# A change to a kernel

A Trainium2 kernel in Tile. Each change is traced through the code before it is run; then its result is given, and at the end why.

## The inputs

The reference program's inputs, by name, type and shape:

~~~text
x: float32 [8, 256, 320]
ctx_2048: float32 [8, 256, 512]
fside_S_0: float32 [256]
L0_xattn_Wq: float32 [320, 320]
L0_xattn_Wk: float32 [320, 512]
L0_xattn_Wv: float32 [320, 512]
L0_xattn_Wk_ip: float32 [320, 512]
L0_xattn_Wv_ip: float32 [320, 512]
L0_xattn_Wo: float32 [320, 320]
L0_xattn_bo: float32 [320]
L1_xattn_W_q: float32 [320, 320]
L1_xattn_W_k: float32 [512, 320]
L1_xattn_W_v: float32 [512, 320]
L1_xattn_W_k_ip: float32 [512, 320]
L1_xattn_W_v_ip: float32 [512, 320]
L1_xattn_W_out: float32 [320, 320]
L1_xattn_b_out: float32 [320]
~~~

## The kernel

This version passes the check below.

~~~python
from contextlib import ExitStack
import concourse.bass as bass
import concourse.tile as tile
from concourse import mybir
from concourse.masks import make_identity
from concourse._compat import with_exitstack
F32 = mybir.dt.float32
AF = mybir.ActivationFunctionType
ALU = mybir.AluOpType
AX = mybir.AxisListType
P = 128
B, S, C = 8, 256, 320
T, E = 256, 512
H, D = 20, 16
NE = E // P
CH = (0, 128, 192)
NC = len(CH)
QUADS = [(m, [8 * m + 2 * j + i for j in range(4)], i) for m in range(2) for i in range(2)]
QUADS += [(2, [16, 18, 17, 19], 2)]
NQ = len(QUADS)
NH = S // P
NPAIR = H // 2
HP = P // 2
QP = P // 4
TXT0 = 77
TXT1 = 252
NIP = T - TXT1
TC1 = TXT1 // 2
SCALE = 0.25
SEM_SCALE = 0.5
EPS2 = 1e-24
WV = D + NIP
W1 = WV + TC1
W2 = WV + TXT1
SHIFT = NQ + 1
@with_exitstack
def kernel_body(
    ctx: ExitStack,
    tc: tile.TileContext,
    x: bass.AP,
    xT: bass.AP,
    enc: bass.AP,
    encT: bass.AP,
    mask: bass.AP,
    WqT: bass.AP,
    WkT: bass.AP,
    WvT: bass.AP,
    WkipT: bass.AP,
    WvipT: bass.AP,
    WoT: bass.AP,
    bo: bass.AP,
    Wq1: bass.AP,
    Wk1: bass.AP,
    Wv1: bass.AP,
    Wkip1: bass.AP,
    Wvip1: bass.AP,
    Wo1: bass.AP,
    bo1: bass.AP,
    out: bass.AP,
):
    nc = tc.nc
    ET = mybir.EngineType
    ctx.enter_context(
        tc.manual_schedule(engines={ET.PE, ET.DVE, ET.Activation, ET.Pool})
    )
    const = ctx.enter_context(tc.tile_pool(name="const", bufs=1))
    io = ctx.enter_context(tc.tile_pool(name="io", bufs=2))
    bp = ctx.enter_context(tc.tile_pool(name="bp", bufs=2))
    work = ctx.enter_context(tc.tile_pool(name="work", bufs=3))
    small = ctx.enter_context(tc.tile_pool(name="small", bufs=2))
    PS = bass.MemoryType.PSUM
    ps_sc = ctx.enter_context(tc.tile_pool(name="ps_sc", bufs=1, space=PS))
    ps_mm = ctx.enter_context(tc.tile_pool(name="ps_mm", bufs=2, space=PS))
    ps_y = ctx.enter_context(tc.tile_pool(name="ps_y", bufs=2, space=PS))
    def mm_tile(name):
        return ps_mm.tile([P, 512], F32, tag="mm", name=name)
    def bc(ap, shape):
        return ap.to_broadcast(shape)
    def twice(*ts):
        for t in ts:
            nc.gpsimd.tensor_copy(t[:, :, C:], t[:, :, C - HP : C])
    def new_c(name, again=0):
        t = const.tile([P, NC, C + again], F32, tag=name, name=name)
        nc.gpsimd.memset(t[0:64, 2, :], 0.0)
        return t
    def new_e(name, pool=const, tag=None, again=0):
        return pool.tile([P, NE, C + again], F32, tag=tag or name, name=name)
    def load_c(t, w, eng):
        eng.dma_start(out=t[:, 0:2, 0:C], in_=w[0:256, :].rearrange("(m p) c -> p m c", p=P))
        eng.dma_start(out=t[64:128, 2, 0:C], in_=w[256:320, :])
    def load_e(t, w, eng):
        n = min(C, t.shape[2])
        eng.dma_start(out=t[:, :, 0:n], in_=w[:, 0:n].rearrange("(k p) c -> p k c", p=P))
    def load_tail(t, w, eng):
        eng.dma_start(
            out=t[:, :, C:], in_=w[:, C - HP :].rearrange("(k p) c -> p k c", p=P)
        )
    def load_xT(b, eng):
        t = io.tile([P, NC, S], F32, tag="xT", name=f"xT_{b}", bufs=1)
        eng.dma_start(out=t[:, 0:2, :], in_=xT[b, 0:256, :].rearrange("(m p) s -> p m s", p=P))
        eng.dma_start(out=t[:, 2, :], in_=xT[b, CH[2] :, :])
        bat[b]["xT"] = t
    def load_encT(b, eng):
        t = io.tile([P, NE, T], F32, tag="encT", name=f"encT_{b}")
        eng.dma_start(out=t, in_=encT[b].rearrange("(k p) t -> p k t", p=P))
        bat[b]["encT"] = t
    def load_resid(b):
        r = bat[b]
        r["x"] = io.tile([P, NH, C], F32, tag="x", name=f"x_{b}", bufs=1)
        nc.sync.dma_start(out=r["x"], in_=x[b].rearrange("(n p) c -> p n c", p=P))
        for half in range(NH):
            nc.gpsimd.tensor_tensor(r["x"][:, half, :], r["x"][:, half, :], bo_b, ALU.add)
    bat = [{} for _ in range(B)]
    load_xT(0, nc.sync)
    load_encT(0, nc.sync)
    wq, wq1 = new_c("wq", HP), new_c("wq1", HP)
    wo, wo1 = new_c("wo"), new_c("wo1")
    wk, wkip = new_e("wk", again=HP), new_e("wkip", again=HP)
    wk1 = const.tile([P, NE, C - HP], F32, tag="wk1", name="wk1")
    wv, wvip, wv1 = new_e("wv"), new_e("wvip"), new_e("wv1", again=NIP)
    wkip1, wvip1 = new_e("wkip1", bp, "gv0", HP), new_e("wvip1", bp, "gv1")
    bo_b = const.tile([P, C], F32, tag="bo_b", name="bo_b")
    bo1_b = const.tile([P, C], F32, tag="bo1_b", name="bo1_b")
    load_c(wq, WqT, nc.scalar)
    load_e(wk, WkT, nc.scalar)
    load_e(wkip, WkipT, nc.scalar)
    load_tail(wk, Wk1, nc.scalar)
    load_tail(wkip, Wk1, nc.scalar)
    load_e(wv, WvT, nc.scalar)
    load_e(wvip, WvipT, nc.scalar)
    ident = const.tile([P, P], F32, tag="ident", name="ident")
    make_identity(nc, ident)
    def band(t, parts, n, step):
        nc.gpsimd.memset(t, 1.0)
        nc.gpsimd.affine_select(
            out=t, in_=t, compare_op=ALU.is_ge, fill=0.0, base=0,
            pattern=[[-step, n]], channel_multiplier=1,
        )
        nc.gpsimd.affine_select(
            out=t, in_=t, compare_op=ALU.is_ge, fill=0.0, base=step - 1,
            pattern=[[step, n]], channel_multiplier=-1,
        )
    head_m = const.tile([P, 8], F32, tag="head_m", name="head_m")
    band(head_m, P, 8, D)
    quad_m = const.tile([P, 3], F32, tag="quad_m", name="quad_m")
    nc.vector.tensor_reduce(
        quad_m[:, 0:2], head_m.rearrange("p (j i) -> p i j", i=2), AX.X, ALU.add
    )
    nc.vector.tensor_tensor(quad_m[:, 2:3], head_m[:, 0:1], head_m[:, 2:3], ALU.add)
    for j in (5, 7):
        nc.vector.tensor_tensor(quad_m[:, 2:3], quad_m[:, 2:3], head_m[:, j : j + 1], ALU.add)
    tok_m = const.tile([P, 2], F32, tag="tok_m", name="tok_m")
    nc.gpsimd.memset(tok_m, 1.0)
    nc.gpsimd.affine_select(
        out=tok_m[:, 0:1], in_=tok_m[:, 0:1], compare_op=ALU.is_ge, fill=0.0,
        base=TXT0 - 1, pattern=[[0, 1]], channel_multiplier=-1,
    )
    nc.gpsimd.affine_select(
        out=tok_m[:, 1:2], in_=tok_m[:, 1:2], compare_op=ALU.is_ge, fill=0.0,
        base=-TXT0, pattern=[[0, 1]], channel_multiplier=1,
    )
    hn_m = const.tile([H * NIP, H], F32, tag="hn_m", name="hn_m")
    band(hn_m, H * NIP, H, NIP)
    def columns(w, k, m):
        return w[:, k, m * P : (m + 1) * P]
    twice(wq)
    NB = B * NIP
    ipnT = const.tile([P, NE, NB], F32, tag="ipnT", name="ipnT")
    kipA = const.tile([P, NC, NB], F32, tag="kipA", name="kipA")
    vipA = const.tile([NB, C], F32, tag="vipA", name="vipA")
    ip = {}
    def ip_squares(_):
        ip["n"] = work.tile([NB, E], F32, tag="et1", name="ip_n", bufs=2)
        ip["rn"] = small.tile([NB, 1], F32, tag="ip_rn", name="ip_rn", bufs=1)
        nc.vector.tensor_tensor_reduce(
            ip["n"], ip_sb, ip_sb, op0=ALU.mult, op1=ALU.add,
            scale=1.0, scalar=0.0, accum_out=ip["rn"],
        )
        nc.vector.tensor_scalar_max(ip["rn"], ip["rn"], EPS2)
    def ip_norm(_):
        nc.scalar.activation(ip["rn"], ip["rn"], AF.Sqrt)
        nc.vector.reciprocal(ip["rn"], ip["rn"])
        nc.vector.tensor_scalar_mul(ip["n"], ip_sb, ip["rn"])
    def ip_T(_):
        ip["T"] = work.tile([P, NE, NB], F32, tag="aT", name="ipT", bufs=2)
        ps = mm_tile("ps_ipT")
        for i, src in enumerate((ip_sb, ip["n"])):
            for k in range(NE):
                nc.tensor.transpose(
                    ps[:, (i * NE + k) * NB : (i * NE + k + 1) * NB],
                    src[:, k * P : (k + 1) * P],
                    ident[:NB, :NB],
                )
        for i, dst in enumerate((ip["T"], ipnT)):
            nc.vector.tensor_copy(
                dst.rearrange("p k n -> p (k n)"), ps[:, i * NE * NB : (i + 1) * NE * NB]
            )
    def ip_k(m):
        ps = mm_tile(f"ps_kip_{m}")
        for k in range(NE):
            nc.tensor.matmul(
                ps[:, :NB],
                columns(wkip1, k, m),
                ip["T"][:, k, :],
                start=(k == 0),
                stop=(k == NE - 1),
            )
        nc.vector.tensor_copy(kipA[:, m, :], ps[:, :NB])
    def ip_v(_):
        ps = mm_tile("ps_vip")
        project_rows(ps[:NB, :C], lambda k: ip["T"][:, k, :], wvip1)
        nc.vector.tensor_copy(vipA, ps[:NB, :C])
    def project_q(dst, src, w, ms, name):
        ps = mm_tile(f"{name}_{ms[0]}")
        for n, m in enumerate(ms):
            for i in range(NC):
                nc.tensor.matmul(
                    ps[:, n * S : (n + 1) * S],
                    columns(w, i, m),
                    src[:, i, :],
                    start=(i == 0),
                    stop=(i == NC - 1),
                )
        nc.scalar.mul(
            dst[:, ms[0] : ms[-1] + 1, :].rearrange("p m s -> p (m s)"),
            ps[:, : len(ms) * S],
            SCALE,
        )
    def project_k(parts, m, name):
        ps = mm_tile(f"{name}_{m}")
        for w, t0, t1, rhs in parts:
            for k in range(NE):
                nc.tensor.matmul(
                    ps[:, t0:t1],
                    columns(w, k, m),
                    rhs(k),
                    start=(k == 0),
                    stop=(k == NE - 1),
                )
        return ps
    def project_rows(ps, lhsT, w):
        for k in range(NE):
            nc.tensor.matmul(ps, lhsT(k), w[:, k, :], start=(k == 0), stop=(k == NE - 1))
    def transposed(src, dst, name):
        ps = mm_tile(f"{name}_ps")
        for m, c0 in enumerate(CH):
            nc.tensor.transpose(ps[:, m * P : (m + 1) * P], src[:, c0 : c0 + P], ident)
        nc.vector.tensor_copy(dst, ps[:, : NC * P].rearrange("p (m s) -> p m s", m=NC))
    def project_out(aT, w, resid, dst, name):
        ps = mm_tile(f"{name}_o")
        for m in range(NC):
            nc.tensor.matmul(
                ps[:, :C], aT[:, m, :], w[:, m, :], start=(m == 0), stop=(m == NC - 1)
            )
        nc.vector.tensor_tensor(dst, ps[:, :C], resid, ALU.add)
    def attn_T(attn, name):
        aT = work.tile([P, NC, P], F32, tag="aT", name=f"{name}_aT", bufs=2)
        transposed(attn, aT, f"{name}_aT")
        return aT
    def masked_q(qT, u, name):
        m, _, i = QUADS[u]
        qz = work.tile([P, S], F32, tag="qz", name=f"{name}_qz", bufs=2)
        nc.gpsimd.tensor_scalar_mul(qz, qT[:, m, :], quad_m[:, i : i + 1])
        return qz
    def scores(qz, kT, u, name):
        sc = [ps_sc.tile([P, NH, T], F32, tag=f"sc{j}", name=f"{name}_{j}") for j in range(4)]
        for half in range(NH):
            for j in range(4):
                rows = slice(j * QP, (j + 1) * QP)
                nc.tensor.matmul(
                    sc[j][:, half, :],
                    qz[rows, half * P : (half + 1) * P],
                    kT(j)[rows, :],
                    start=True,
                    stop=True,
                )
        return sc
    def unit(layer, b, g, sc, home):
        name = f"{layer}_{b}_{g}"
        nmx = (P, 2, NH, 2) if layer == 0 else (P, 2, NH)
        def pairs(pool, shape, tag, bufs):
            return [
                pool.tile(list(shape), F32, tag=tag, name=f"{tag}_{name}_{x}", bufs=bufs)
                for x in range(2)
            ]
        return {
            "b": b,
            "g": g,
            "sc": sc,
            "nmx": pairs(small, nmx, f"nmx{layer}", 4),
            "e": pairs(work, (P, 2, NH, T), f"e{home}", 2 + home),
            "et": pairs(work, (P, 2, 2, NH, P), f"et{home}", 2),
        }
    def transposed_probs(u, j, tn, t0, copy=None):
        x, i = divmod(j, 2)
        ps = u["sc"][j][:tn].rearrange("p n t -> p (n t)")
        v = ps.rearrange("p (c n s) -> p c n s", c=2, n=NH)
        for c in range(2):
            for half in range(NH):
                nc.tensor.transpose(
                    v[:, c, half, :],
                    u["e"][x][:, i, half, t0 + c * tn : t0 + (c + 1) * tn],
                    ident,
                )
        copy = copy or (nc.vector.tensor_copy if j < 3 else nc.scalar.copy)
        copy(u["et"][x][:tn, i].rearrange("p c n s -> p (c n s)"), ps)
    q0 = const.tile([P, NC, S], F32, tag="q0", name="q0")
    k0 = const.tile([P, NC, T], F32, tag="k0", name="k0")
    v0 = [const.tile([P, 2, H, 2, D], F32, tag=f"v0_{i}", name=f"v0_{i}") for i in range(2)]
    for t in v0:
        nc.gpsimd.memset(t[:, 1, :, 0, :], 0.0)
    q1 = const.tile([P, NC, S], F32, tag="q1", name="q1")
    W_K1 = T + TC1 + NIP
    k1 = const.tile([P, 2, W_K1], F32, tag="k1", name="k1")
    k1c = [const.tile([P, W_K1], F32, tag=f"k1c_{i}", name=f"k1c_{i}") for i in range(2)]
    def l0_q(b, ms):
        project_q(q0, bat[b]["xT"], wq, ms, f"q0_{b}")
    kt = const.tile([P, NC, TXT0], F32, tag="kt", name="kt")
    def load_texts(b):
        t = io.tile([P, NE, 2, TXT0], F32, tag="texts", name=f"texts_{b}", bufs=1)
        for i in range(2):
            nc.sync.dma_start(
                out=t[:, :, i, :],
                in_=encT[b + 1 - i].rearrange("(k p) t -> p k t", p=P)[:, :, :TXT0],
            )
        bat[b]["texts"] = t
    def l0_k(b, m):
        encT_b = bat[b]["encT"]
        two, kept = b >= 2 and b % 2 == 0, b >= 2 and b % 2 == 1
        ip = lambda k: encT_b[:, k, TXT0:T]
        if two:
            t0 = TXT0
            text = bat[b]["texts"]
            parts = [
                (wk, 0, 2 * TXT0, lambda k: text[:, k, :, :].rearrange("p i t -> p (i t)")),
                (wkip, 2 * TXT0, TXT0 + T, ip),
            ]
        elif kept:
            t0 = -TXT0
            parts = [(wkip, 0, T - TXT0, ip)]
        else:
            t0 = 0
            parts = [(wk, 0, TXT0, lambda k: encT_b[:, k, :TXT0]), (wkip, TXT0, T, ip)]
        ps = project_k(parts, m, f"k0_{b}")
        first = TXT0 if kept else 0
        low, high, kc = slice(0, HP), slice(HP, P), k1c[b % 2]
        if m < 2:
            nc.scalar.copy(k0[:, m, first:T], ps[:, t0 + first : t0 + T])
            if kept:
                nc.gpsimd.tensor_copy(k0[:, m, :TXT0], kt[:, m, :])
        else:
            for rows in (low, high):
                nc.scalar.copy(k0[rows, m, first:T], ps[low, t0 + first : t0 + T])
                if kept:
                    nc.scalar.copy(k0[rows, m, :TXT0], kt[low, m, :])
            for rows in (low, high):
                nc.scalar.copy(kc[rows, NIP + first : T], ps[high, t0 + first : t0 + TXT1])
                if kept:
                    nc.scalar.copy(kc[rows, NIP : NIP + TXT0], kt[high, m, :])
        if two:
            nc.scalar.copy(kt[:, m, :], ps[:, :TXT0])
    def l0_v(b, i):
        ps = mm_tile(f"v0_{b}_{i}")
        cols = slice(0, P) if i < 2 else slice(P, T)
        project_rows(ps[:, :C], lambda k: bat[b]["encT"][:, k, cols], wv if i == 0 else wvip)
        v = ps[:, :C].rearrange("p (h d) -> p h d", d=D)
        if i < 2:
            nc.scalar.mul(v0[b % 2][:, 0, :, i, :], v, tok_m[:, i : i + 1])
        else:
            nc.scalar.copy(v0[b % 2][:, 1, :, 1, :], v)
    SPAN0 = ((0, TXT0), (TXT0, T))
    def l0_begin(b, g):
        u = unit(0, b, g, scores(qz[0], lambda j: k0[:, QUADS[g][0], :], g, f"sc0_{b}_{g}"), 0)
        u["den"] = small.tile([P, NH, 4, 2], F32, tag="den0", name=f"den0_{b}_{g}")
        return u
    def l0_max(u, x):
        for j in range(2):
            for a, (t0, t1) in enumerate(SPAN0):
                nc.vector.tensor_reduce(
                    u["nmx"][x][:, j, :, a],
                    u["sc"][2 * x + j][:, :, t0:t1],
                    AX.X,
                    ALU.max,
                    negate=True,
                )
    def l0_exp(u, x):
        for j in range(2):
            for half in range(NH):
                for a, (t0, t1) in enumerate(SPAN0):
                    nc.scalar.activation(
                        u["e"][x][:, j, half, t0:t1],
                        u["sc"][2 * x + j][:, half, t0:t1],
                        AF.Exp,
                        bias=u["nmx"][x][:, j, half, a : a + 1],
                        accum_out=u["den"][:, half, 2 * x + j, a : a + 1],
                    )
    def l0_transposed(u, j):
        transposed_probs(u, j, P, 0)
    def l0_values(u):
        name = f"{u['b']}_{u['g']}"
        o = ps_y.tile([P, S], F32, tag="y", name=f"oT_{name}")
        heads = QUADS[u["g"]][1]
        for c in range(2):
            for j, h in enumerate(heads):
                nc.tensor.matmul(
                    o[j * QP : (j + 1) * QP, :],
                    v0[u["b"] % 2][:, c, h, :, :].rearrange("p a d -> p (a d)"),
                    u["et"][j // 2][:, j % 2, c, :, :].rearrange("p n s -> p (n s)"),
                    start=(c == 0),
                    stop=(c == 1),
                )
        u["rden"] = small.tile([P, NH, 4, 2], F32, tag="rden0", name=f"rden0_{name}")
        nc.vector.reciprocal(u["rden"], u["den"])
        u["o"] = work.tile([P, S], F32, tag="oT", name=f"oT_sb_{name}", bufs=1)
        nc.scalar.copy(u["o"], o)
    def l0_attn(u):
        r = bat[u["b"]]
        m, _, i = QUADS[u["g"]]
        name = f"{u['b']}_{u['g']}"
        if u["g"] == 0:
            r["attn"] = work.tile([P, NH, C], F32, tag="attn0", name=f"attn0_{name}", bufs=1)
        ps = ps_y.tile([P, S], F32, tag="y", name=f"o0_{name}")
        for half in range(NH):
            nc.tensor.transpose(
                ps[:, half * P : (half + 1) * P], u["o"][:, half * P : (half + 1) * P], ident
            )
        rden = u["rden"]
        o = work.tile([P, NH, 4, 2, D], F32, tag="o0", name=f"o0_sb_{name}", bufs=1)
        nc.vector.tensor_tensor(
            o.rearrange("p n j a d -> p (n j a) d"),
            ps.rearrange("p (x d) -> p x d", d=D),
            bc(rden.rearrange("p n j a -> p (n j a)").unsqueeze(2), [P, NH * 8, D]),
            ALU.mult,
        )
        for half in range(NH):
            at = r["attn"][:, half, m * P : min(m * P + P, C)].rearrange(
                "p (j i d) -> p i j d", i=2, d=D
            )
            nc.gpsimd.tensor_tensor(
                at[:, i] if m < 2 else at,
                o[:, half, :, 0, :] if m < 2 else o[:, half, :, 0, :].rearrange("p (i j) d -> p i j d", i=2),
                o[:, half, :, 1, :] if m < 2 else o[:, half, :, 1, :].rearrange("p (i j) d -> p i j d", i=2),
                ALU.add,
            )
    def l0_attn_T(b, half):
        r = bat[b]
        r["aT", half] = attn_T(r["attn"][:, half, :], f"p0_{b}_{half}")
    def l0_out(b, half):
        r = bat[b]
        if half == 0:
            r["x1"] = bp.tile([P, NH, C], F32, tag="x1", name=f"x1_{b}")
        project_out(
            r["aT", half], wo, r["x"][:, half, :], r["x1"][:, half, :], f"p0_{b}_{half}"
        )
    def l1_kip(b, m, k):
        for c0 in (0, T + TC1):
            nc.gpsimd.tensor_copy(k[:, c0 : c0 + NIP], kipA[:, m, b * NIP : (b + 1) * NIP])
    def l1_k(b, m):
        encT_b = bat[b]["encT"]
        ps = project_k([(wk1, 0, TXT1, lambda k: encT_b[:, k, :TXT1])], m, f"k1_{b}")
        nc.scalar.copy(k1[:, m, NIP:T], ps[:, :TXT1])
        nc.scalar.copy(k1[:, m, T : T + TC1], ps[:, :TC1])
        l1_kip(b, m, k1[:, m, :])
        if m == 0:
            kc = k1c[b % 2]
            nc.gpsimd.tensor_copy(kc[:, T : T + TC1], kc[:, NIP : NIP + TC1])
            l1_kip(b, 2, kc)
    def l1_ip(b):
        nc.gpsimd.tensor_copy(wv1[:, :, C:], ipnT[:, :, b * NIP : (b + 1) * NIP])
    def l1_gram(b, c):
        r = bat[b]
        encT_b = r["encT"]
        if c == 0:
            r["gv"] = [
                bp.tile([TC1, NPAIR, w + 2 * WV], F32, tag=f"gv{i}", name=f"gv{i}_{b}")
                for i, w in enumerate((3 * TC1, TC1))
            ]
        gv = r["gv"][c]
        ps = mm_tile(f"g{c}_{b}")
        n = TXT1 - c * TC1
        for k in range(NE):
            nc.tensor.matmul(
                ps[:TC1, :n],
                encT_b[:, k, c * TC1 : (c + 1) * TC1],
                encT_b[:, k, c * TC1 : TXT1],
                start=(k == 0),
                stop=(k == NE - 1),
            )
        blocks = ((TC1, 2.0), (0, 1.0), (TC1, 2.0)) if c == 0 else ((0, 1.0),)
        for i, (t0, f) in enumerate(blocks):
            nc.scalar.mul(
                gv[:, 0, WV + i * TC1 : WV + (i + 1) * TC1], ps[:TC1, t0 : t0 + TC1], f
            )
        n = len(blocks) * TC1
        nc.gpsimd.tensor_copy(
            gv[:, 1:, WV : WV + n],
            bc(gv[:, 0, WV : WV + n].unsqueeze(1), [TC1, NPAIR - 1, n]),
        )
    def l1_v(b, c):
        r = bat[b]
        encT_b, gv = r["encT"], r["gv"][c]
        ps = mm_tile(f"v1_{b}_{c}")
        project_rows(
            ps[:TC1, : C + NIP], lambda k: encT_b[:, k, c * TC1 : (c + 1) * TC1], wv1
        )
        v = ps[:TC1, :C].rearrange("p (g a d) -> p g a d", a=2, d=D)
        for a, c0 in enumerate((0, gv.shape[2] - WV)):
            nc.scalar.copy(gv[:, :, c0 : c0 + D], v[:, :, a, :])
            nc.scalar.copy(
                gv[:, :, c0 + D : c0 + WV],
                bc(ps[:TC1, C : C + NIP].unsqueeze(1), [TC1, NPAIR, NIP]),
            )
    def l1_image(b):
        r = bat[b]
        rows = work.tile([H * NIP, C], F32, tag="attn1", name=f"vip_rows_{b}", bufs=3)
        for n in range(NIP):
            nc.sync.dma_start(
                out=rows[n : H * NIP : NIP, :],
                in_=bc(vipA[b * NIP + n : b * NIP + n + 1, :].unsqueeze(1), [1, H, C]),
            )
        r["vip"] = bp.tile([H * NIP, H, D], F32, tag="vip", name=f"vip_{b}", bufs=1)
        nc.gpsimd.tensor_tensor(
            r["vip"],
            rows.rearrange("p (h d) -> p h d", d=D),
            bc(hn_m.unsqueeze(2), [H * NIP, H, D]),
            ALU.mult,
        )
    def l1_xT(b):
        r = bat[b]
        r["x1T"] = io.tile([P, NC, S], F32, tag="xT", name=f"x1T_{b}", bufs=1)
        for half in range(NH):
            cols = slice(half * P, (half + 1) * P)
            transposed(r["x1"][:, half, :], r["x1T"][:, :, cols], f"x1T_{b}_{half}")
        for half in range(NH):
            nc.gpsimd.tensor_tensor(r["x1"][:, half, :], r["x1"][:, half, :], bo1_b, ALU.add)
    def l1_q(b, ms):
        project_q(q1, bat[b]["x1T"], wq1, ms, f"q1_{b}")
    def is_odd(u):
        return [QUADS[u][1][2 * x] % 2 for x in range(2)]
    def l1_begin(b, g, home):
        r = bat[b]
        if g == 0:
            r["den1"] = small.tile([P, NH, H], F32, tag="den1", name=f"den1_{b}")
            r["n2"] = small.tile([P, NH, H], F32, tag="n2", name=f"n2_{b}")
            r["num1"] = bp.tile([P, NH, H, WV], F32, tag="num1", name=f"num1_{b}")
            r["aip"] = bp.tile([P, NH, H, NIP], F32, tag="aip", name=f"aip_{b}")
        odd = is_odd(g)
        m = QUADS[g][0]
        k = k1[:, m, :] if m < 2 else k1c[b % 2]
        keys = (k[:, W_K1 - T :], k[:, :T])
        u = unit(1, b, g, scores(qz[1], lambda j: keys[odd[j // 2]], g, f"sc1_{b}_{g}"), home)
        u["t0"] = [NIP * o for o in odd]
        return u
    def l1_image_scores(u, x, j, copy):
        h, sc = QUADS[u["g"]][1][2 * x + j], u["sc"][2 * x + j]
        ip = 0 if u["t0"][x] else TXT1
        copy(bat[u["b"]]["aip"][:, :, h, :], sc[:, :, ip : ip + NIP])
    def l1_max(u, x, image=True):
        t0 = u["t0"][x]
        for j in range(2):
            nc.vector.tensor_reduce(
                u["nmx"][x][:, j, :],
                u["sc"][2 * x + j][:, :, t0 : t0 + TXT1],
                AX.X,
                ALU.max,
                negate=True,
            )
            if image:
                l1_image_scores(u, x, j, nc.vector.tensor_copy)
    def l1_exp(u, x):
        t0 = u["t0"][x]
        for j in range(2):
            h = QUADS[u["g"]][1][2 * x + j]
            for half in range(NH):
                nc.scalar.activation(
                    u["e"][x][:, j, half, t0 : t0 + TXT1],
                    u["sc"][2 * x + j][:, half, t0 : t0 + TXT1],
                    AF.Exp,
                    bias=u["nmx"][x][:, j, half : half + 1],
                    accum_out=bat[u["b"]]["den1"][:, half, h : h + 1],
                )
    def l1_transposed(u, j, copy=None):
        transposed_probs(u, j, TC1, u["t0"][j // 2], copy)
    def l1_values(u, j, halves=range(NH), copy=nc.vector.tensor_copy):
        r = bat[u["b"]]
        h = QUADS[u["g"]][1][j]
        g, odd = divmod(h, 2)
        et, gv, t0 = u["et"][j // 2][:TC1, j % 2], r["gv"], u["t0"][j // 2]
        full, part, into = slice(0, W2), slice(0, W1), slice(0, W1)
        v0, g0 = 0, WV
        if odd:
            full, part, into = slice(W1, W1 + W2), slice(WV, WV + W1), slice(TC1, W2)
            v0, g0 = TXT1, 0
        for half in halves:
            y = ps_y.tile([P, W2], F32, tag="y", name=f"y_{u['b']}_{half}_{h}")
            nc.tensor.matmul(
                y, et[:, 1 - odd, half, :], gv[0][:, g, full], start=True, stop=False
            )
            nc.tensor.matmul(
                y[:, into], et[:, odd, half, :], gv[1][:, g, part], start=False, stop=True
            )
            e = u["e"][j // 2][:, j % 2, half, t0 : t0 + TXT1]
            nc.vector.tensor_tensor_reduce(
                e, y[:, g0 : g0 + TXT1], e, op0=ALU.mult, op1=ALU.add,
                scale=1.0, scalar=0.0, accum_out=r["n2"][:, half, h : h + 1],
            )
            copy(r["num1"][:, half, h, :], y[:, v0 : v0 + WV])
    ALL = slice(0, H)
    def by_head(r, name, b):
        if name not in r:
            r[name] = small.tile([P, NH, H], F32, tag=name, name=f"{name}_{b}", bufs=1)
        return r[name]
    def by_n(t):
        n = t.shape[2]
        return bc(t.unsqueeze(3), [P, NH, n, NIP])
    def l1_den(b, hs=ALL):
        r = bat[b]
        den = r["den1"][:, :, hs]
        nc.vector.reciprocal(by_head(r, "rden1", b)[:, :, hs], den)
        nc.vector.tensor_tensor(by_head(r, "nrm", b)[:, :, hs], den, den, ALU.mult)
    def l1_norm(b, hs=ALL):
        r = bat[b]
        n2 = r["n2"][:, :, hs]
        nrm = by_head(r, "nrm", b)[:, :, hs]
        nc.vector.scalar_tensor_tensor(nrm, nrm, EPS2, n2, ALU.mult, ALU.max)
        nc.scalar.activation(nrm, nrm, AF.Sqrt, scale=1.0 / SEM_SCALE**2)
        one = small.tile([P, 1], F32, tag="one", name=f"one_{b}", bufs=1)
        nc.scalar.activation(one, msk[:, 0:1], AF.Exp)
    def l1_fused(b, hs=ALL, eng=nc.gpsimd):
        r = bat[b]
        nrm = r["nrm"][:, :, hs]
        nc.vector.reciprocal(nrm, nrm)
        if "fus" not in r:
            r["fus"] = small.tile([P, NH, H, NIP], F32, tag="fus", name=f"fus_{b}", bufs=1)
        fus = r["fus"][:, :, hs, :]
        eng.tensor_tensor(fus, r["num1"][:, :, hs, D:], by_n(nrm), ALU.mult)
        eng.tensor_tensor(fus, fus, r["aip"][:, :, hs, :], ALU.add)
    def l1_fused_exp(b, hs=ALL, eng=nc.gpsimd):
        r = bat[b]
        fus, mx = r["fus"][:, :, hs, :], by_head(r, "mx", b)[:, :, hs]
        nc.vector.tensor_reduce(mx, fus, AX.X, ALU.max)
        eng.tensor_tensor(fus, fus, by_n(mx), ALU.subtract)
        f2 = fus.rearrange("p n h k -> p n (h k)")
        nc.scalar.activation(f2, f2, AF.Exp)
    def l1_probs(b, hs=ALL, eng=nc.gpsimd):
        r = bat[b]
        fus, g = r["fus"][:, :, hs, :], by_head(r, "gip", b)
        nc.vector.tensor_reduce(g[:, :, hs], fus, AX.X, ALU.add)
        nc.vector.reciprocal(g[:, :, hs], g[:, :, hs])
        for half in range(NH):
            eng.tensor_scalar_mul(g[:, half, hs], g[:, half, hs], msk[:, half : half + 1])
        eng.tensor_tensor(fus, fus, by_n(g[:, :, hs]), ALU.mult)
    def l1_text(b, hs=ALL):
        r = bat[b]
        if "attn1" not in r:
            r["attn1"] = [
                work.tile([P, C], F32, tag="attn1", name=f"attn1_{b}_{half}", bufs=3)
                for half in range(NH)
            ]
        for half in range(NH):
            nc.gpsimd.tensor_tensor(
                r["attn1"][half].rearrange("p (h d) -> p h d", d=D)[:, hs, :],
                r["num1"][:, half, hs, 0:D],
                bc(r["rden1"][:, half, hs].unsqueeze(2), [P, hs.stop - hs.start, D]),
                ALU.mult,
            )
    def l1_probs_T(b, hs=ALL, ps=None):
        r = bat[b]
        rows = hs.stop * NIP
        if ps is None:
            ps = mm_tile(f"pT_{b}")
        for half in range(NH):
            nc.tensor.transpose(
                ps[:rows, half * P : (half + 1) * P],
                r["fus"][:, half, : hs.stop, :].rearrange("p h k -> p (h k)"),
                ident,
            )
        if "pT" not in r:
            r["pT"] = small.tile([H * NIP, NH * P], F32, tag="pT", name=f"pT_sb_{b}", bufs=1)
        nc.vector.tensor_copy(r["pT"][:rows], ps[:rows, : NH * P])
    def l1_attn(b):
        r = bat[b]
        o = []
        for half in range(NH):
            o.append(mm_tile(f"ipo_{b}_{half}")[:, :C])
            nc.tensor.matmul(
                o[half],
                r["pT"][:, half * P : (half + 1) * P],
                r["vip"].rearrange("p h d -> p (h d)"),
                start=True,
                stop=True,
            )
        for half in range(NH):
            attn = r["attn1"][half]
            nc.vector.tensor_tensor(attn, attn, o[half], ALU.add)
    def l1_attn_T(b, half):
        r = bat[b]
        r["aT1", half] = attn_T(r["attn1"][half], f"p1_{b}_{half}")
    def l1_out(b, half):
        r = bat[b]
        osb = work.tile([P, C], F32, tag="attn1", name=f"osb_{b}_{half}", bufs=3)
        project_out(r["aT1", half], wo1, r["x1"][:, half, :], osb, f"p1_{b}_{half}")
        nc.sync.dma_start(out=out[b, half * P : (half + 1) * P, :], in_=osb)
    def l1_end(b, u):
        r = bat[b]
        first, last = slice(0, 16), slice(16, H)
        def tile(j, name):
            return ps_sc.tile([P, NH * S], F32, tag=f"sc{j}", name=f"end_{name}")
        def values(j, half):
            l1_values(u, j, (half,), nc.scalar.copy)
        def chunk(t, m):
            return t[:, CH[m] : CH[m] + P]
        def text(ps, ms):
            for i, m in enumerate(ms):
                for half in range(NH):
                    c0 = i * S + half * P
                    nc.tensor.matmul(
                        ps[:, c0 : c0 + P], chunk(r["attn1"][half], m), ident,
                        start=i == half == 0, stop=False,
                    )
        def image(ps, ms, hs):
            rows = hs.stop * NIP
            vip = r["vip"].rearrange("p h d -> p (h d)")[:rows]
            for i, m in enumerate(ms):
                nc.tensor.matmul(
                    ps[:, i * S : (i + 1) * S], chunk(vip, m), r["pT"][:rows],
                    start=False, stop=m == ms[-1],
                )
        def keep(ps, ms):
            n = len(ms)
            v = ps[:, : n * S].rearrange("p (m n s) -> p m n s", m=n, n=NH)
            for half, copy in enumerate((nc.vector.tensor_copy, nc.scalar.copy)):
                copy(aT[half][:, ms[0] : ms[0] + n, :], v[:, :, half, :])
        def project(half, m):
            nc.tensor.matmul(
                o[half][:, :C], aT[half][:, m, :], wo1[:, m, :], start=(m == 0), stop=(m == 2)
            )
        aT = [
            work.tile([P, NC, P], F32, tag="aT", name=f"end_aT_{half}", bufs=2)
            for half in range(NH)
        ]
        o = [tile(2 + half, f"o_{half}") for half in range(NH)]
        l1_den(b)
        l1_norm(b, first)
        values(0, 0)
        l1_text(b, first)
        values(0, 1)
        l1_fused(b, first)
        values(1, 0)
        values(1, 1)
        l1_fused_exp(b, first)
        sums = tile(0, "aT")
        text(sums, (0, 1))
        values(2, 0)
        values(2, 1)
        l1_probs(b, first)
        values(3, 0)
        values(3, 1)
        l1_norm(b, last)
        l1_text(b, last)
        l1_probs_T(b, first, tile(1, "pT"))
        l1_fused(b, last, nc.vector)
        l1_fused_exp(b, last, nc.vector)
        image(sums, (0, 1), first)
        keep(sums, (0, 1))
        sums = mm_tile("end_aT2")
        text(sums, (2,))
        l1_probs(b, last, nc.vector)
        project(0, 0)
        project(0, 1)
        project(1, 0)
        l1_probs_T(b, last, tile(1, "pT2"))
        project(1, 1)
        image(sums, (2,), last)
        keep(sums, (2,))
        for half, eng in enumerate((nc.sync, nc.scalar)):
            project(half, 2)
            osb = work.tile([P, C], F32, tag="attn1", name=f"osb_{b}_{half}", bufs=3)
            nc.vector.tensor_tensor(osb, o[half][:, :C], r["x1"][:, half, :], ALU.add)
            eng.dma_start(out=out[b, half * P : (half + 1) * P, :], in_=osb)
    msk = const.tile([P, NH], F32, tag="msk", name="msk")
    ip_sb = bp.tile([NB, E], F32, tag="num1", name="ip_sb")
    def load_late():
        load_e(wk1, Wk1, nc.gpsimd)
        load_e(wkip1, Wkip1, nc.gpsimd)
        load_e(wvip1, Wvip1, nc.gpsimd)
        for b in range(B):
            nc.gpsimd.dma_start(out=ip_sb[b * NIP : (b + 1) * NIP, :], in_=enc[b, TXT1:T, :])
        nc.gpsimd.dma_start(out=bo_b, in_=bo.partition_broadcast(P))
        load_e(wv1, Wv1, nc.gpsimd)
        load_c(wo, WoT, nc.gpsimd)
        load_c(wq1, Wq1, nc.gpsimd)
        load_c(wo1, Wo1, nc.gpsimd)
        nc.gpsimd.dma_start(out=bo1_b, in_=bo1.partition_broadcast(P))
        nc.gpsimd.dma_start(
            out=msk, in_=mask.rearrange("(n p) -> p n", p=P), allow_slow_non_contiguous=True
        )
    def fillers(n, place):
        b, s = divmod(n, NQ)
        ahead, now, last, old = b + 1, b, b - 1, b - 2
        plan = {
            (0, 0): [(l0_v, now, 2)],
            (0, 1): [(l0_q, now, (2,))],
            (0, 2): [(l0_attn_T, last, 0), (l1_image, old)],
            (0, 3): [(l0_attn_T, last, 1), (l0_out, last, 0), (l0_out, last, 1)],
            (0, 4): [(l1_k, last, 0)],
            (0, 5): [(l1_xT, last)],
            (0, 6): [(l1_q, last, (0, 1))],
            (1, 0): [(l0_k, now, 1)],
            (1, 1): [(l1_q, last, (2,))],
            (1, 4): [(l1_k, last, 1)],
            (1, 5): [(l1_ip, now), (l1_gram, now, 0)],
            (2, 0): [(l1_v, now, 0)],
            (2, 1): [(l1_gram, now, 1), (l1_den, old), (l1_norm, old)],
            (2, 2): [(l0_k, now, 2)],
            (2, 4): [(l0_v, ahead, 0), (l1_fused, old)],
            (2, 6): [(l1_fused_exp, old)],
            (3, 0): [(l1_v, now, 1)],
            (3, 3): [(l1_probs, old)],
            (3, 4): [(l0_q, ahead, (0, 1))],
            (3, 5): [(l1_probs_T, old), (l1_text, old), (l0_v, ahead, 1)],
            (4, 0): [(l0_k, ahead, 0)],
            (4, 1): [(l1_attn, old)],
            (4, 2): [(l1_attn_T, old, 0)],
            (4, 3): [(l1_attn_T, old, 1)],
            (4, 4): [(l1_out, old, 0)],
            (4, 5): [(l1_out, old, 1)],
        }
        if n <= NQ + 2:
            plan = (
                {
                    0: [(l0_v, 0, 0), (l0_v, 0, 1)],
                    1: [(l0_v, 0, 2)],
                },
                {
                    0: [(l0_k, 0, 1)],
                    1: [(l0_k, 0, 2)],
                    2: [(l0_q, 0, (2,))],
                },
                {
                    0: [(l1_gram, 0, 0), (l0_v, 1, 0)],
                    1: [(l0_k, 1, 0), (ip_squares, 0)],
                    2: [(ip_norm, 0)],
                },
                {
                    0: [(l0_v, 1, 1), (l0_q, 1, (0, 1))],
                    1: [(ip_T, 0), (l0_v, 1, 2)],
                    2: [(ip_v, 0)],
                },
                {
                    0: [(l1_ip, 0), (l1_v, 0, 0), (l1_v, 0, 1)],
                    1: [(ip_k, 0), (l1_gram, 0, 1)],
                    2: [(ip_k, 1)],
                },
                {
                    0: [(l0_k, 1, 1), (ip_k, 2), (l0_q, 1, (2,))],
                    1: [(l1_k, 0, 0)],
                    2: [(l0_attn_T, 0, 0), (l0_attn_T, 0, 1), (l0_out, 0, 0), (l0_out, 0, 1)],
                    5: [(l1_xT, 0)],
                    6: [(l1_q, 0, (0, 1))],
                },
                {
                    0: [(l1_k, 0, 1)],
                    1: [(l1_q, 0, (2,))],
                    2: [(l0_k, 1, 2)],
                    4: [(l1_ip, 1), (l1_gram, 1, 0)],
                    5: [(l1_gram, 1, 1)],
                },
                {
                    0: [(l1_v, 1, 0)],
                    4: [(l0_v, 2, 0)],
                },
            )[n]
            plan = {(s, at): f for at, f in plan.items()}
        for f, at, *args in plan.get((s, place), ()):
            if 0 <= at < B:
                f(at, *args)
    N0 = B * NQ
    def queries(layer, n):
        n -= SHIFT * layer
        if not 0 <= n < N0:
            return None
        b, g = divmod(n, NQ)
        return masked_q((q0, q1)[layer], g, f"sc{layer}_{b}_{g}")
    def part(f, u, *args):
        if u is not None:
            f(u, *args)
    def begin1(n):
        if qz[1] is None:
            return None
        return l1_begin(*divmod(n - SHIFT, NQ), 1 if n < N0 else n % 2)
    def both_layers(n, u, v1):
        u0 = l0_begin(*divmod(n, NQ))
        for pair in range(2):
            l0_max(u0, pair)
        l0_exp(u0, 0)
        late = n > NQ and n % NQ == 3
        if late:
            l0_exp(u0, 1)
        fillers(n, 0)
        if not late:
            l0_exp(u0, 1)
        part(l1_values, v1, 0, (0,))
        l0_transposed(u0, 0)
        part(l1_values, v1, 0, (1,))
        l0_transposed(u0, 1)
        part(l0_attn, u)
        fillers(n, 1)
        part(l1_values, v1, 1, (0,))
        l0_transposed(u0, 2)
        part(l1_values, v1, 1, (1,))
        l0_transposed(u0, 3)
        fillers(n, 2)
        part(l1_values, v1, 2)
        qz[1] = queries(1, n)
        qz[0] = queries(0, n + 1)
        fillers(n, 3)
        u1 = begin1(n)
        for pair in range(2):
            part(l1_max, u1, pair)
        part(l1_exp, u1, 0)
        fillers(n, 4)
        part(l1_exp, u1, 1)
        part(l1_values, v1, 3, (0,))
        part(l1_transposed, u1, 0)
        part(l1_transposed, u1, 1)
        fillers(n, 5)
        part(l1_values, v1, 3, (1,))
        part(l1_transposed, u1, 2)
        part(l1_transposed, u1, 3)
        fillers(n, 6)
        l0_values(u0)
        return u0, u1
    def layer_1(n, u, v1):
        fillers(n, 0)
        fillers(n, 1)
        part(l0_attn, u)
        u1 = begin1(n)
        if (n + 1 - SHIFT) % NQ:
            qz[1] = queries(1, n + 1)
        for pair in range(2):
            l1_max(u1, pair, False)
            l1_values(v1, pair, (0,), nc.scalar.copy)
            l1_exp(u1, pair)
            l1_values(v1, pair, (1,))
            fillers(n, 2 + pair)
        for head in range(4):
            l1_image_scores(u1, head // 2, head % 2, nc.scalar.copy)
        fillers(n, 4)
        part(l1_values, v1, 2)
        for head in range(4):
            if head == 2:
                fillers(n, 5)
            part(l1_transposed, u1, head, nc.scalar.copy)
        part(l1_values, v1, 3)
        fillers(n, 6)
        return None, u1
    l0_q(0, (0, 1))
    l0_k(0, 0)
    qz = [queries(0, 0), None]
    before = (None, None)
    for n in range(N0 + SHIFT):
        b, s = divmod(n, NQ)
        if s == 1 and 0 < b < B:
            load_resid(b)
        if s == (2 if b else 1) and b + 1 < B:
            load_encT(b + 1, nc.sync if b else nc.scalar)
        if s == 3 and b % 2 and b + 1 < B:
            load_texts(b + 1)
        if s == (3 if b else 2) and b + 1 < B:
            load_xT(b + 1, nc.sync if b else nc.scalar)
        before = (both_layers if n < N0 else layer_1)(n, *before)
        if n + 1 == N0 or n >= N0 and (n + 1 - SHIFT) % NQ == 0:
            qz[1] = queries(1, n + 1)
        if n == 0:
            load_late()
            twice(wkip1, wq1)
            load_resid(0)
    l1_end(B - 1, before[1])
_OUTS = [((B, S, C), "float32")]
def kernel(**inputs):
    import numpy as _np
    import concourse.bacc as _bacc
    import concourse.tile as _tile
    from concourse import mybir as _mybir
    from concourse.bass_utils import run_bass_kernel_spmd as _run
    def get(name):
        return _np.asarray(inputs[name])
    x, enc = get("x"), get("ctx_2048")
    given = {
        "x": x,
        "xT": x.transpose(0, 2, 1),
        "enc": enc,
        "encT": enc.transpose(0, 2, 1),
        "mask": get("fside_S_0"),
        "WqT": get("L0_xattn_Wq").T,
        "WkT": get("L0_xattn_Wk").T,
        "WvT": get("L0_xattn_Wv").T,
        "WkipT": get("L0_xattn_Wk_ip").T,
        "WvipT": get("L0_xattn_Wv_ip").T,
        "WoT": get("L0_xattn_Wo").T,
        "bo": get("L0_xattn_bo"),
        "Wq1": get("L1_xattn_W_q"),
        "Wk1": get("L1_xattn_W_k"),
        "Wv1": get("L1_xattn_W_v"),
        "Wkip1": get("L1_xattn_W_k_ip"),
        "Wvip1": get("L1_xattn_W_v_ip"),
        "Wo1": get("L1_xattn_W_out"),
        "bo1": get("L1_xattn_b_out"),
    }
    nc = _bacc.Bacc("TRN2", target_bir_lowering=False, num_devices=1)
    arrays, args = {}, []
    for name, a in given.items():
        a = _np.ascontiguousarray(a)
        arrays[f"in_{name}_dram"] = a
        args.append(
            nc.dram_tensor(
                f"in_{name}_dram", a.shape, _mybir.dt.from_np(a.dtype), kind="ExternalInput"
            ).ap()
        )
    for i, (shape, dtype) in enumerate(_OUTS):
        dt = _mybir.dt.from_np(_np.dtype(dtype))
        args.append(nc.dram_tensor(f"out_{i}_dram", shape, dt, kind="ExternalOutput").ap())
    with _tile.TileContext(nc) as tc:
        kernel_body(tc, *args)
    r = _run(nc, [arrays], core_ids=[0])
    got = tuple(r.results[0][f"out_{i}_dram"] for i in range(len(_OUTS)))
    return got[0]
~~~

## The check

Each version is built for the chip and then run in the instruction-level simulator with its race detector on. The run must end, and the outputs must be finite and agree with the reference within bounds. A version can fail by a data race, a semaphore race, a deadlock, NaN or inf, wrong values, a read of memory that it has not written, or a refusal by the build. The simulator fills memory that was never written with NaN and refuses most reads of bytes that still belong to an earlier tile. Tile gives a tile its slot at its first write; tiles of one tag take their slots in the order in which the code first writes them, while other ready work may be reordered; a deadlock over slots is found when the kernel is built.

## Change 1, to the kernel above

~~~diff
--- before.py
+++ after.py
@@ -872,6 +872,23 @@
                 },
             )[n]
             plan = {(s, at): f for at, f in plan.items()}
+        if b % 2 == 0 and b >= 2 and ahead < B:
+            plan[3, 4] = [(l0_q, ahead, (0,))]
+            plan[4, 0] = [(l0_q, ahead, (1,)), (l0_k, ahead, 0)]
+        if (b, s) == (1, 4):
+            plan[4, 4] = [(l0_v, ahead, 2)]
+        if (b, s) == (2, 0):
+            plan[0, 0], plan[0, 1] = plan[0, 1], []
+        if b == B - 1:
+            plan[0, 1] = []
+            plan[2, 2] = []
+            plan[2, 4] = [(l0_q, now, (2,)), (l1_fused, old)]
+            plan[3, 0] = [(l0_k, now, 2)]
+            plan[3, 4] = [(l1_k, now, 0)]
+            plan[4, 0] = [(l1_v, now, 1)]
+        if b == B:
+            plan[0, 4] = [(l1_k, last, 1)]
+            plan[1, 4] = []
         for f, at, *args in plan.get((s, place), ()):
             if 0 <= at < B:
                 f(at, *args)
@@ -894,7 +911,7 @@
         for pair in range(2):
             l0_max(u0, pair)
         l0_exp(u0, 0)
-        late = n > NQ and n % NQ == 3
+        late = n > NQ and n % NQ == (3 if n < N0 - NQ else 4)
         if late:
             l0_exp(u0, 1)
         fillers(n, 0)
~~~

### Trace

1. Hunks in order.
 - 1a: for even b from 2 with b+1 < 8 (b = 2, 4, 6), `l0_q(ahead)` is split: chunk 0 stays at place (3,4), and chunk 1 goes to (4,0) before `l0_k(ahead, 0)`. It touches q0, tag "xT" and tag "mm".
 - 1b: at (b,s) = (1,4), `l0_v(2, 2)` runs at place 4. It touches v0[0] and encT_2.
 - 1c: at (2,0), place 0 gets `l0_q(2, (2,))` and place 1 becomes empty.
 - 1d: for b = 7, `l0_q(7, (2,))` moves from (0,1) to (2,4), `l0_k(7, 2)` from (2,2) to (3,0), `l1_k(7, 0)` to (3,4), and `l1_v(7, 1)` from (3,0) to (4,0). These touch q0, xT_7, k0, k1c[1], k1 and gv1.
 - 1e: for b = 8, (0,4) becomes `l1_k(7, 1)` and (1,4) becomes empty.
 - 1f: `late` uses remainder 4 instead of 3 for n ≥ 35.

2. Constants: NQ = 5, N0 = 40, SHIFT = 6. The key is (s, place), where s is n % 5. For n ≤ 7 the small tables apply and b ≤ 1, so no override fires there. The first override is at n = 9.

3. 1a, taken at b = 2. `load_xT(3)` is issued at n = 13, before `both_layers(13)`. At n = 13, `queries(0, 14)` reads q0 chunk 2, and place 4 then writes chunk 0 of batch 3. Chunk 0 of batch 2 was last read for g = 1. At n = 14, place 0 writes chunk 1, whose last reader was the g = 3 query issued at n = 12. `queries(0, 15)`, between places 2 and 3, reads chunk 0 and finds it written. In `project_q` with ms = (1,), the destination is `dst[:, 1:2, :]` and the source is `ps[:, :256]`, so the shapes agree. `l0_k(3, 0)` keeps its place. This hunk closes.

4. 1b and 1c. At n = 9, is encT_2 present? `if s == (2 if b else 1) and b + 1 < B: load_encT(...)` loaded it at n = 7. `l0_v(2, 2)` writes `v0[0][:, 1, :, 1, :]`. Its last reader was `l0_values` for batch 0 at n = 4, so the write is late enough and Tile orders it. At n = 10, `plan[0, 0], plan[0, 1] = plan[0, 1], []` drops the old `l0_v(2, 2)`, which has already been done. The query of q0 chunk 2 for g = 4 of batch 1 was issued at n = 8, so rewriting chunk 2 at n = 10 is safe. Both hunks close.

5. 1d, the move of `l0_q(7, (2,))`. The reader of q0 chunk 2 is `queries(0, 39)`, issued at n = 38. The new writer is at n = 37, place 4, so the value of q0 would arrive in time. The source is `bat[7]["xT"]`. Who else uses that slot? `load_xT` has `t = io.tile([P, NC, S], F32, tag="xT", name=f"xT_{b}", bufs=1)`, and `l1_xT` has `r["x1T"] = io.tile([P, NC, S], F32, tag="xT", name=f"x1T_{b}", bufs=1)`. One tag with one buffer means xT_7 and x1T_6 share the same bytes.

6. The order for that slot is run by hand.
 - n = 33 (b = 6, s = 3): the DMA writes xT_7.
 - n = 33, place 4: `l0_q(7, (0,))` reads it.
 - n = 34, place 0: `l0_q(7, (1,))` reads it.
 - n = 35, place 1: before the change chunk 2 was read here, which was the last use. Now `plan[0, 1] = []` leaves nothing.
 - n = 35, place 5: `(0, 5): [(l1_xT, last)]` is not overridden, so `l1_xT(6)` transposes x1 and DVE copies into x1T_6. This is the first write of the next "xT" tile.
 - n = 35, place 6: `l1_q(6, (0, 1))` on PE reads x1T_6.
 - n = 36, place 1: `l1_q(6, (2,))` reads x1T_6.
 - n = 37, place 4: `l0_q(7, (2,))` on PE reads xT_7.

7. Can the slot be freed before n = 37? A tile's release depends on all its accessors, and the matmuls with `src[:, i, :]` at n = 37 are accessors of xT_7. The DVE copy into x1T_6 at n = 35 therefore waits for those PE matmuls. PE has the `l1_q(6, ...)` matmuls at n = 35 ahead of them, and those need x1T_6.

8. Could the scheduler lift the n = 37 matmuls ahead? `tc.manual_schedule(engines={ET.PE, ET.DVE, ET.Activation, ET.Pool})` names both PE and DVE, so their program order is kept. DVE is blocked as well, because the copy stands before everything it does at n = 36 and 37. The cycle is DVE copy → release of xT_7 → PE `l0_q` at n = 37 → PE `l1_q` at n = 35 → DVE copy. No second buffer exists for the tag. For b = 2, 4 and 6 the chunk 2 read stays at (0,1), or (0,0) for b = 2, ahead of (0,5), so only b = 7 closes this loop.

9. Remaining parts of 1d.
 - `l0_k(7, 2)` at n = 38, place 0, writes k0 chunk 2 and k1c[1]. The scores of g = 4 come at n = 39. k1c[1] was last read for batch 5, g = 4, at n = 35.
 - `l1_k(7, 0)` at n = 38, place 4, rewrites k1 chunk 0. Batch 6 used it for g = 0 and 1 at n = 36 and 37. Its copy inside `kc` reads what `l0_k(7, 2)` wrote at place 0 of the same trip.
 - `l1_v(7, 1)` at n = 39 precedes the values of batch 7, which begin at n = 42.
 These close.

10. 1e: at n = 40, `l1_k(7, 1)` rewrites k1 chunk 1 after g = 2 and 3 of batch 6 used it at n = 38 and 39. Batch 7 first needs it at g = 2, n = 43. Dropping (1,4) loses nothing, since chunk 1 is done at n = 40 and chunk 0 was done at n = 38. 1f only places the second `l0_exp` before the fillers at n = 39 instead of n = 38. Its inputs are the scores and nmx made just above. Both close.

11. Weighing: the moves respect the lifetimes of q0, k0, k1 and v0, but not that of the single "xT" slot. xT_7 is still to be read at n = 37 while x1T_6 must be written and read at n = 35 and 36. The cycle is present on every schedule that manual order allows, and slot deadlocks are found at build, before any value is computed. The forecast is a deadlock over the "xT" slot. A refused stale read would be the less likely form, because the release waits for every accessor.

Verdict before the run: it deadlocks (chance of passing: 3 in 100).

### Result

The version deadlocked.

~~~text
DeadlockException: Deadlock detected!
Tile x1T_6_7742 (needed by I-7747, InstTensorCopy from kernel.py::248) is waiting for a slot of tag 'xT' of pool 'io' (bufs=1); all of that tag's slots are held by xT_7_7097.
If the tiles on a line above must be live at the same time, raise bufs= for their tag or give some of them another tag.
  line 1041, in kernel: with _tile.TileContext(nc) as tc:
~~~

## Trying a fix

Steps 6 to 8 hold the fault: x1T_6_7742, awaited by copy I-7747, is the step's n = 35 tile, and the holder xT_7_7097 with bufs=1 awaits the chunk 2 read at n = 37. `plan[0, 1] = []` and its new place (2,4) set it off; the read must precede place (0,5).

~~~diff
--- before.py
+++ after.py
@@ -881,7 +881,6 @@
             plan[0, 0], plan[0, 1] = plan[0, 1], []
         if b == B - 1:
-            plan[0, 1] = []
             plan[2, 2] = []
-            plan[2, 4] = [(l0_q, now, (2,)), (l1_fused, old)]
+            plan[2, 4] = [(l1_fused, old)]
             plan[3, 0] = [(l0_k, now, 2)]
             plan[3, 4] = [(l1_k, now, 0)]
~~~

Batch 7's chunk 2 projection returns to n = 35, place 1, so xT_7 has its last read before x1T_6 is first written at place 5. The query for g = 4 of batch 6 was issued at n = 33, so q0 chunk 2 is free. No tile or byte is added. The remaining risk is a hidden fault in the later `l0_k`, `l1_k` and `l1_v` moves, but their readers and writers stay in order by recount. Chance of passing: 94 in 100.

The patched version passed the check.

The run confirms that the order of the read of xT_7 before `l1_xT(6)` ends the deadlock; the patched version was not run on a chip. The patch cures the fault and gives up one part of the change, the later place of `l0_q(7, (2,))`. The "must precede" written before the run holds while both tiles share one slot: the message also names a higher bufs= or another tag as remedies, and neither was tried. The kept moves passed together, none alone.

## Why change 1 failed

With bufs=1, a tile's last use has to stand, in each engine's kept order, before the work that waits for the next tile of its tag. The message shows the one slot held, and the release of a tile depends on all its accessors. That `manual_schedule` keeps the code order of PE and DVE is a reading of its name and arguments; the deadlock and the pass of the patch fit it. Before the change, place (0,1) ahead of place (0,5) protected these lines.

On a chip. The build stops while the instructions are being ordered, so no program exists and nothing reaches a chip.

The trace in hindsight. The forecast was right. Steps 5 to 8 decided it, and they hold: one slot for two tiles, then the trips run by hand. The result bears out step 8 on whether the n = 37 matmuls could be lifted ahead; that step rested on a reading of `manual_schedule` whose definition is not printed. The pass of the patched version supports steps 3, 4 and 10 and the moves of step 9, taken together, since it keeps them all; no run tested one of them alone.

To carry over. When a change moves the last use of a tile later in a hand-ordered schedule, list every function that writes a tile of the same tag. With bufs=1, check that neither the moved use nor anything ahead of it in its engine's kept order waits, directly or through another engine, for the next tile's first write. With more buffers, make the same check against the tile that needs the old one's slot.
